# A change to a kernel

A Trainium2 kernel in Tile for eight cores. Each change is traced through the code before it is run; then its result is given, and at the end why.

## The inputs

From the reference program:

~~~python
kernel_name = 'mk_seq_preln_d1_jaxref_r4_bbcf32'
~~~

The reference program's inputs, by name, type and shape, before any split over the cores:

~~~text
L0_attn_x: bfloat16 [2, 2048, 512]
L0_attn_wq_w: bfloat16 [512, 512]
L0_attn_wq_b: bfloat16 [512]
L0_attn_wk_w: bfloat16 [512, 512]
L0_attn_wk_b: bfloat16 [512]
L0_attn_wkl_w: bfloat16 [512, 128]
L0_attn_wkl_b: bfloat16 [128]
L0_attn_wv_w: bfloat16 [512, 512]
L0_attn_wv_b: bfloat16 [512]
L0_attn_wvl_w: bfloat16 [512, 128]
L0_attn_wvl_b: bfloat16 [128]
L0_attn_upk_w: bfloat16 [16, 128, 32]
L0_attn_upk_b: bfloat16 [16, 32]
L0_attn_upv_w: bfloat16 [16, 128, 32]
L0_attn_upv_b: bfloat16 [16, 32]
L0_attn_wo_w: bfloat16 [512, 512]
L0_attn_wo_b: bfloat16 [512]
L0_ffn_gate_w: bfloat16 [8, 512]
L0_ffn_w_gate: bfloat16 [8, 512, 352]
L0_ffn_w_up: bfloat16 [8, 512, 352]
L0_ffn_w_down: bfloat16 [8, 352, 512]
L0_ffn_sw_gate: bfloat16 [512, 352]
L0_ffn_sw_up: bfloat16 [512, 352]
L0_ffn_sw_down: bfloat16 [352, 512]
~~~

## The kernel

This version passes the check below. Lines that stand in the diff are not repeated here, as marked.

~~~python
import concourse.bass as bass
import concourse.tile as tile
from concourse import mybir
from concourse.kernels.custom_comms.mesh import (
    tile_mesh_allgather_device,
    tile_mesh_alltoall_device,
)
F32 = mybir.dt.float32
F16 = mybir.dt.float16
BF16 = mybir.dt.bfloat16
ACT = mybir.ActivationFunctionType
ALU = mybir.AluOpType
AX = mybir.AxisListType
GROUPS = [list(range(8))]
NEG = -3.0e38
MASKV = -1.0e30
def input_shard_spec():
    hd = ("core_b", "hbm")
    return {
        "L0_attn_wq_w": (None, hd),
        "L0_attn_wq_b": (hd,),
        "L0_attn_upk_w": (hd, None, None),
        "L0_attn_upv_w": (hd, None, None),
        "L0_attn_upv_b": (hd, None),
    }
def kernel(tc, ins, outs):
    nc = tc.nc
    out = outs[0]
    A = lambda n: ins["L0_attn_" + n]
    Fi = lambda n: ins["L0_ffn_" + n]
# ... lines 31 to 36 stand in the diff
    with contextlib.ExitStack() as es:
# ... lines 38 to 72 stand in the diff
        for dc in range(4):
            nc.sync.dma_start(out=gw[:, dc, :], in_=Fi("gate_w")[:, dc * 128:(dc + 1) * 128].rearrange("e p -> p e"))
        xres = big.tile([128, 4, D], BF16, name="xres")
        for b in range(2):
            for j in range(4):
                nc.sync.dma_start(out=xres[64 * b:64 * b + 64, j, :],
                                  in_=xflat[bass.ds(pid * 64 + b * S + j * 512, 64), :])
        wob = cst.tile([128, D], BF16, name="wob")
        nc.sync.dma_start(out=wob[:], in_=A("wo_b")[:].unsqueeze(0).to_broadcast([128, D]))
        wg = big.tile([128, 4, NF], BF16, name="wg")
        wu = big.tile([128, 4, NF], BF16, name="wu")
        wd = big.tile([128, NCH, D], BF16, name="wd")
        for (t, rn, sn) in ((wg, "w_gate", "sw_gate"), (wu, "w_up", "sw_up")):
            for dc in range(4):
                nc.sync.dma_start(out=t[:, dc, 0:2816].rearrange("p (e f) -> p e f", e=8),
                                  in_=Fi(rn)[:, dc * 128:(dc + 1) * 128, :].rearrange("e p f -> p e f"))
            nc.sync.dma_start(out=t[:, :, 2816:3168], in_=Fi(sn)[:, :].rearrange("(c p) f -> p c f", p=128))
        nc.sync.dma_start(out=wd[:, 0:22, :],
                          in_=Fi("w_down")[:, :, :].rearrange("e f d -> (e f) d").rearrange("(c p) d -> p c d", p=128))
# ... lines 92 to 273 stand in the diff
        xbs = [big.tile([128, 2, D], F32, name="xb%d" % k, tag="ev", bufs=4) for k in range(2)]
        for j in range(4):
            nc.gpsimd.tensor_tensor(out=xbs[j // 2][:, j % 2, :], in0=xres[:, j, :], in1=wob[:], op=ALU.add)
        for j in range(4):
            px = ps1.tile([128, 512], F32, name="px", tag="p1")
            av = at[j][:].rearrange("p (b g) t -> p g b t", b=2)
            for g in range(4):
                atg = wk_pool.tile([128, 2, 64], F16, name="atg")
# ... lines 282 to 288 stand in the diff
                nc.tensor.transpose(pt[:, dc, :], xn[:, dc * 128:(dc + 1) * 128], ident[:])
            nc.vector.tensor_copy(out=x2T[:, :, j * 128:(j + 1) * 128], in_=pt[:])
            pl = ps1.tile([128, 512], F32, name="pl", tag="p1")
            for dc in range(4):
                nc.tensor.matmul(pl[:, 0:8], lhsT=x2T[:, dc, j * 128:(j + 1) * 128], rhs=gw[:, dc, :], start=dc == 0, stop=dc == 3)
            lg = wk_pool.tile([128, 8], F32, name="lg")
            nc.vector.tensor_tensor(out=lg[:], in0=pl[:, 0:8], in1=tieb[:], op=ALU.add)
            v8 = wk_pool.tile([128, 8], F32, name="v8")
            nc.vector.max(out=v8[:], in_=lg[:])
            msk = wk_pool.tile([128, 8], F32, name="msk")
            nc.vector.tensor_scalar(msk[:], lg[:], v8[:, 1:2], None, op0=ALU.is_ge)
            nv = wk_pool.tile([128, 1], F32, name="nv")
            nc.vector.tensor_scalar(nv[:], v8[:, 0:1], -1.0, None, op0=ALU.mult)
            ex = wk_pool.tile([128, 8], F32, name="ex")
            nc.scalar.activation(ex[:], lg[:], ACT.Exp, bias=nv[:], scale=1.0)
            em = wk_pool.tile([128, 8], F32, name="em")
            sm = wk_pool.tile([128, 1], F32, name="sm")
            nc.vector.tensor_tensor(out=em[:], in0=ex[:], in1=msk[:], op=ALU.mult)
            nc.vector.tensor_reduce(out=sm[:], in_=em[:], axis=AX.X, op=ALU.add)
            rsm = wk_pool.tile([128, 1], F32, name="rsm")
            nc.vector.reciprocal(rsm[:], sm[:])
            gt = wk_pool.tile([128, 128], F16, name="gt")
            nc.gpsimd.memset(gt[:], 0.0)
            nc.vector.tensor_scalar(gt[:, 0:8], em[:], rsm[:], None, op0=ALU.mult)
            nc.vector.memset(gt[:, 8:9], 1.0)
            pg = ps1.tile([128, 128], F16, name="pg", tag="p1")
# ... lines 315 to 322 stand in the diff
            cs = slice(c * 128, c * 128 + m)
            gu = ps2.tile([128, 2, 512], F32, name="gu", tag="p2")
            for k, wt in enumerate((wg, wu)):
                for dc in range(4):
                    nc.tensor.matmul(gu[:m, k, :], lhsT=wt[:, dc, cs], rhs=x2T[:, dc, :], start=dc == 0, stop=dc == 3)
            sg = wk_pool.tile([128, 512], F16, name="sg")
            nc.scalar.activation(sg[:m, :], gu[:m, 0, :], ACT.Silu)
            if c < 22:
                G = ps1.tile([128, 512], F32, name="G", tag="p1")
                nc.tensor.matmul(G[:m, :], lhsT=sel[:, cs], rhs=gT[:], start=True, stop=True)
                tt = wk_pool.tile([128, 512], F16, name="tt")
                nc.vector.tensor_tensor(out=tt[:m, :], in0=gu[:m, 1, :], in1=sg[:m, :], op=ALU.mult)
                nc.vector.tensor_tensor(out=hc(c)[0][:m, hc(c)[1], :], in0=G[:m, :], in1=tt[:m, :], op=ALU.mult)
# ... lines 336 to 342 stand in the diff
            yo = wk_pool.tile([128, 512], BF16, name="yo")
            nc.vector.tensor_tensor(out=yo[:], in0=py[:], in1=x1[:, j, :], op=ALU.add)
            for hf in range(2):
                fs = slice(256 * hf, 256 * hf + 256)
                ev = big.tile([128, 8, 256], BF16, name="ev", tag="ev", bufs=4)
                tile_mesh_allgather_device(tc, ev[:], yo[:, fs], "R p f -> S p R f", replica_groups=GROUPS)
                for b in range(2):
                    nc.sync.dma_start(out=out[b, j * 512:(j + 1) * 512, fs].rearrange("(r t) d -> t r d", t=64),
                                      in_=ev[64 * b:64 * b + 64, :, :])
~~~

## The check

Each version is built for the chip and then run in the instruction-level simulator with its race detector on. The run must end, and the outputs must be finite and agree with the reference within bounds. A version can fail by a data race, a semaphore race, a deadlock, NaN or inf, wrong values, a read of memory that it has not written, or a refusal by the build. The simulator fills memory that was never written with NaN and refuses most reads of bytes that still belong to an earlier tile. Tile gives a tile its slot at its first write; tiles of one tag take their slots in the order in which the code first writes them, while other ready work may be reordered; a deadlock over slots is found when the kernel is built. The race detector takes semaphore waits and drains, with what follows from them, as order. Queue order serves between TensorE's matmuls and transposes, except in the row-tile case below; on another engine it does not order a compute instruction's write after an earlier compute instruction's read, whatever the distance. It also counts as data races, when nothing orders them, two engines on one PSUM bank and 32-partition quadrant, reads included; two matmuls from different row tiles of one tiling mode into one bank and quadrant; and two Pool instructions in which different Q7 cores both read or both write the same 16 partitions, the cores being counted from each operand's start partition. A wait on an engine's compute instruction covers its earlier compute instructions. Most reads of SBUF or PSUM bytes last written under another tensor's name are refused, padding included.

## Change 1, to the kernel above

~~~diff
--- before.py
+++ after.py
@@ -31,6 +31,7 @@
     x = A("x")
     S, D, NF = 2048, 512, 3168
     NCH = 25
+    SC = 32.0 ** -0.5
     pid = nc.partition_id()
     xflat = x[:, :, :].rearrange("b s d -> (b s) d")
     import contextlib
@@ -38,35 +39,44 @@
         cst = es.enter_context(tc.sbuf_pool(name="cst", bufs=1))
         wk_pool = es.enter_context(tc.sbuf_pool(name="wk", bufs=2))
         big = es.enter_context(tc.sbuf_pool(name="big", bufs=1))
-        ppool = es.enter_context(tc.sbuf_pool(name="pp", bufs=2))
-        ps1 = es.enter_context(tc.psum_pool(name="ps1", bufs=2))
+        ppool = es.enter_context(tc.sbuf_pool(name="pp", bufs=4))
+        ps1 = es.enter_context(tc.psum_pool(name="ps1", bufs=3))
         ps2 = es.enter_context(tc.psum_pool(name="ps2", bufs=2))
         psO = es.enter_context(tc.psum_pool(name="psO", bufs=1))
-        xt = big.tile([128, 16, D], BF16, name="xt")
-        for c in range(4):
-            src = xflat[bass.ds((pid // 4) * S + c * 512, 512), :]
-            eng = nc.sync if c % 2 == 0 else nc.scalar
-            eng.dma_start(out=xt[:, 4 * c:4 * c + 4, :], in_=src.rearrange("(t p) d -> p t d", p=128))
-        wq = cst.tile([128, 4, 128], BF16, name="wq")
-        nc.scalar.dma_start(out=wq[:], in_=A("wq_w")[:, :].rearrange("(c p) o -> p c o", p=128))
-        bq = cst.tile([128, 1], BF16, name="bq")
-        nc.scalar.dma_start(out=bq[:], in_=A("wq_b")[:].unsqueeze(1))
         wlat = {}
         for n in ("k", "v"):
             wT = big.tile([128, 4, D], BF16, name="w%sT" % n, tag="ev", bufs=4)
             wn = big.tile([128, 4, D], BF16, name="w%sn" % n, tag="ev", bufs=4)
-            nc.sync.dma_start(out=wn[:], in_=A("w%s_w" % n)[:, :].rearrange("(c p) o -> p c o", p=128))
             wl = cst.tile([128, 4, 128], BF16, name="w%sl" % n)
-            nc.scalar.dma_start(out=wl[:], in_=A("w%sl_w" % n)[:, :].rearrange("(c p) o -> p c o", p=128))
             up = cst.tile([128, 4, 32], BF16, name="up%s" % n)
-            nc.scalar.dma_start(out=up[:], in_=A("up%s_w" % n)[:, :, :].rearrange("h l e -> l h e"))
             wlat[n] = (wn, wT, wl, up)
+        xt = big.tile([128, 16, D], BF16, name="xt")
+        wq = cst.tile([128, 4, 128], BF16, name="wq")
+        bq = cst.tile([128, 2], BF16, name="bq")
         bv = cst.tile([128, 4], BF16, name="bv")
-        nc.scalar.dma_start(out=bv[:], in_=A("wv_b")[:].rearrange("(c p) -> p c", p=128))
         bvl = cst.tile([128, 1], BF16, name="bvl")
-        nc.scalar.dma_start(out=bvl[:], in_=A("wvl_b")[:].unsqueeze(1))
         upvb = cst.tile([128, 1], BF16, name="upvb")
-        nc.scalar.dma_start(out=upvb[:], in_=A("upv_b")[:, :].rearrange("h e -> (h e)").unsqueeze(1))
+        def xload(eng, c):
+            src = xflat[bass.ds((pid // 4) * S + c * 512, 512), :]
+            eng.dma_start(out=xt[:, 4 * c:4 * c + 4, :], in_=src.rearrange("(t p) d -> p t d", p=128))
+        nc.sync.dma_start(out=wlat["k"][0][:], in_=A("wk_w")[:, :].rearrange("(c p) o -> p c o", p=128))
+        nc.scalar.dma_start(out=wlat["k"][2][:], in_=A("wkl_w")[:, :].rearrange("(c p) o -> p c o", p=128))
+        nc.scalar.dma_start(out=wlat["k"][3][:], in_=A("upk_w")[:, :, :].rearrange("h l e -> l h e"))
+        nc.gpsimd.memset(bq[:], 0.0)
+        xload(nc.sync, 0)
+        nc.scalar.dma_start(out=wq[:], in_=A("wq_w")[:, :].rearrange("(c p) o -> p c o", p=128))
+        nc.scalar.dma_start(out=wlat["v"][0][:], in_=A("wv_w")[:, :].rearrange("(c p) o -> p c o", p=128))
+        xload(nc.sync, 1)
+        for s in range(2):
+            nc.scalar.dma_start(out=bq[64 * s:64 * s + 32, :],
+                                in_=A("wq_b")[:].rearrange("(pr s e) -> s e pr", s=2, e=32)[s])
+        nc.scalar.dma_start(out=wlat["v"][2][:], in_=A("wvl_w")[:, :].rearrange("(c p) o -> p c o", p=128))
+        nc.scalar.dma_start(out=wlat["v"][3][:], in_=A("upv_w")[:, :, :].rearrange("h l e -> l h e"))
+        xload(nc.sync, 2)
+        xload(nc.sync, 3)
+        nc.sync.dma_start(out=bv[:], in_=A("wv_b")[:].rearrange("(c p) -> p c", p=128))
+        nc.sync.dma_start(out=bvl[:], in_=A("wvl_b")[:].unsqueeze(1))
+        nc.sync.dma_start(out=upvb[:], in_=A("upv_b")[:, :].rearrange("h e -> (h e)").unsqueeze(1))
         wo = cst.tile([128, 4, D], BF16, name="wo")
         nc.sync.dma_start(out=wo[:], in_=A("wo_w")[:, :].rearrange("(c p) o -> p c o", p=128))
         gw = cst.tile([128, 4, 8], BF16, name="gw")
@@ -92,182 +102,309 @@
         nc.sync.dma_start(out=wd[:, 22:24, :], in_=Fi("sw_down")[0:256, :].rearrange("(c p) d -> p c d", p=128))
         nc.sync.dma_start(out=wd[0:96, 24, :], in_=Fi("sw_down")[256:352, :])
         ident = cst.tile([128, 128], F16, name="ident")
+        identb = cst.tile([128, 128], BF16, name="identb")
         nc.gpsimd.memset(ident[:], 1.0)
         nc.gpsimd.affine_select(out=ident[:], in_=ident[:], pattern=[[1, 128]], base=0, channel_multiplier=-1,
                                 compare_op=ALU.is_equal, fill=0.0)
-        identb = cst.tile([128, 128], BF16, name="identb")
         nc.gpsimd.tensor_copy(out=identb[:], in_=ident[:])
         ones = cst.tile([128, 32], BF16, name="ones")
         nc.gpsimd.memset(ones[:], 1.0)
-        orow = cst.tile([128, 128], BF16, name="orow")
-        nc.gpsimd.memset(orow[:], 0.0)
-        for h in range(4):
-            nc.vector.memset(orow[32 * h:32 * h + 1, :], 1.0)
-        mask = cst.tile([128, 512], F32, name="mask")
-        nc.gpsimd.memset(mask[:], 0.0)
-        nc.gpsimd.affine_select(out=mask[:, 384:512], in_=mask[:, 384:512], pattern=[[-1, 128]], base=0,
-                                channel_multiplier=1, compare_op=ALU.is_ge, fill=MASKV)
-        mE = cst.tile([128, 4, 128], BF16, name="mE")
-        mM = cst.tile([128, 4, 128], BF16, name="mM")
-        nc.gpsimd.memset(mE[:], 0.0)
-        nc.gpsimd.memset(mM[:], 0.0)
-        for h in range(4):
-            hs = slice(32 * h, 32 * h + 32)
-            nc.gpsimd.affine_select(out=mE[hs], in_=mE[hs], pattern=[[-32, 4], [1, 128]], base=0, channel_multiplier=-1,
+        mhalf = cst.tile([128, 4], F32, name="mhalf")
+        nc.gpsimd.memset(mhalf[:], -0.5)
+        arow = cst.tile([128, 1], F32, name="arow")
+        nc.gpsimd.memset(arow[:], 0.0)
+        for s in range(2):
+            nc.gpsimd.memset(arow[64 * s + 32:64 * s + 33, :], 1.0)
+        mE = cst.tile([128, 2, 128], BF16, name="mE")
+        m1 = cst.tile([128, 2, 128], BF16, name="m1")
+        m2 = cst.tile([128, 2, 128], BF16, name="m2")
+        for t in (mE, m1, m2):
+            nc.gpsimd.memset(t[:], 0.0)
+        for s in range(2):
+            hs = slice(64 * s, 64 * s + 64)
+            nc.gpsimd.affine_select(out=mE[hs], in_=mE[hs], pattern=[[-64, 2], [1, 128]], base=0, channel_multiplier=-1,
                                     compare_op=ALU.not_equal, fill=1.0)
-            nc.gpsimd.affine_select(out=mM[hs], in_=mM[hs], pattern=[[-32, 4], [1, 128]], base=0, channel_multiplier=-1,
+            nc.gpsimd.affine_select(out=m2[hs], in_=m2[hs], pattern=[[-64, 2], [1, 128]], base=0, channel_multiplier=-1,
                                     compare_op=ALU.is_ge, fill=MASKV)
-        negm = []
-        for t in range(4):
-            nm = cst.tile([128, 128], BF16, name="negm%d" % t)
+            nc.gpsimd.affine_select(out=m1[hs], in_=m1[hs], pattern=[[64, 2], [-1, 128]], base=0, channel_multiplier=1,
+                                    compare_op=ALU.is_ge, fill=MASKV)
+        ngm = []
+        for t in range(2):
+            nm = cst.tile([128, 2, 2, 128], F16, name="ngm%d" % t)
             nc.gpsimd.memset(nm[:], 0.0)
-            negm.append(nm)
+            ngm.append(nm)
+        wqp = cst.tile([128, 4, 2, 128], BF16, name="wqp")
+        nc.gpsimd.memset(wqp[:], 0.0)
+        wkp = cst.tile([128, 4, 2, 128], F16, name="wkp")
+        nc.gpsimd.memset(wkp[:], 0.0)
+        wvo = cst.tile([128, 4, 128], F16, name="wvo")
+        Vx = big.tile([128, 16, 128], F16, name="V")
+        strips = lambda t: t[:].rearrange("p c r (s e) -> p (c r s) e", s=2)[:, :, 0:32]
+        nc.gpsimd.tensor_copy(out=strips(wqp), in_=wq[:].rearrange("p c (h e) -> p (c h) e", e=32))
+        bqf = cst.tile([128, 2], F32, name="bqf")
+        nc.gpsimd.tensor_scalar(bqf[:], bq[:], SC, None, op0=ALU.mult)
+        sel = cst.tile([128, NF], F16, name="sel")
+        tieb = cst.tile([128, 8], F32, name="tieb")
         eps = cst.tile([128, 1], F32, name="eps")
-        nc.gpsimd.memset(eps[:], 1e-5)
-        sel = cst.tile([128, NF], F16, name="sel")
-        nc.gpsimd.memset(sel[:], 1.0)
-        nc.gpsimd.affine_select(out=sel[:], in_=sel[:], pattern=[[1, NF]], base=0, channel_multiplier=-352,
-                                compare_op=ALU.is_ge, fill=0.0)
-        nc.gpsimd.affine_select(out=sel[:], in_=sel[:], pattern=[[-1, NF]], base=351, channel_multiplier=352,
-                                compare_op=ALU.is_ge, fill=0.0)
-        tieb = cst.tile([128, 8], F32, name="tieb")
-        nc.gpsimd.iota(tieb[:], pattern=[[1, 8]], base=0, channel_multiplier=0, allow_small_or_imprecise_dtypes=True)
-        nc.gpsimd.tensor_scalar(tieb[:], tieb[:], -1e-6, 0.0, op0=ALU.mult, op1=ALU.add)
-        wown = {}
-        for n in ("k", "v"):
+        def late_constants():
+            nc.gpsimd.memset(eps[:], 1e-5)
+            nc.gpsimd.memset(sel[:], 1.0)
+            nc.gpsimd.affine_select(out=sel[:], in_=sel[:], pattern=[[1, NF]], base=0, channel_multiplier=-352,
+                                    compare_op=ALU.is_ge, fill=0.0)
+            nc.gpsimd.affine_select(out=sel[:], in_=sel[:], pattern=[[-1, NF]], base=351, channel_multiplier=352,
+                                    compare_op=ALU.is_ge, fill=0.0)
+            nc.gpsimd.iota(tieb[:], pattern=[[1, 8]], base=0, channel_multiplier=0, allow_small_or_imprecise_dtypes=True)
+            nc.gpsimd.tensor_scalar(tieb[:], tieb[:], -1e-6, 0.0, op0=ALU.mult, op1=ALU.add)
+        def fold(n):
             wn, wT, wl, up = wlat[n]
             for oc in range(4):
                 pt = ps1.tile([128, 512], BF16, name="pt", tag="p1")
                 for dc in range(4):
                     nc.tensor.transpose(pt[:, dc * 128:(dc + 1) * 128], wn[:, dc, oc * 128:(oc + 1) * 128], identb[:])
-                nc.vector.tensor_copy(out=wT[:, oc, :], in_=pt[:])
-            pw = ps2.tile([128, 512], F32, name="pw", tag="p2")
+                if oc % 2 == 0:
+                    nc.vector.tensor_copy(out=wT[:, oc, :], in_=pt[:])
+                else:
+                    nc.scalar.copy(wT[:, oc, :], pt[:])
+            pw = ps1.tile([128, 512], F32, name="pw", tag="p1")
             for oc in range(4):
                 nc.tensor.matmul(pw[:], lhsT=wl[:, oc, :], rhs=wT[:, oc, :], start=oc == 0, stop=oc == 3)
             wlT = cst.tile([128, D], F16, name="wl%sT" % n)
             nc.scalar.copy(wlT[:], pw[:])
-            pw2 = ps2.tile([128, 512], F32, name="pw2", tag="p2")
+            pw2 = ps1.tile([128, 512], F32, name="pw2", tag="p1")
             for dc in range(4):
                 nc.tensor.matmul(pw2[:, dc * 128:(dc + 1) * 128], lhsT=wlT[:, dc * 128:(dc + 1) * 128],
                                  rhs=up[:].rearrange("p h e -> p (h e)"), start=True, stop=True)
-            wo_n = cst.tile([128, 4, 128], F16, name="wown%s" % n)
-            nc.scalar.copy(wo_n[:].rearrange("p c o -> p (c o)"), pw2[:])
-            wown[n] = wo_n
-        pb = ps1.tile([128, 512], F32, name="pb", tag="p1")
-        for oc in range(4):
-            nc.tensor.matmul(pb[:, 0:1], lhsT=wlat["v"][2][:, oc, :], rhs=bv[:, oc:oc + 1], start=oc == 0, stop=oc == 3)
-        bvl2 = cst.tile([128, 1], F16, name="bvl2")
-        nc.vector.tensor_tensor(out=bvl2[:], in0=pb[:, 0:1], in1=bvl[:], op=ALU.add)
-        pb2 = ps1.tile([128, 512], F32, name="pb2", tag="p1")
-        nc.tensor.matmul(pb2[:, 0:1], lhsT=wlat["v"][3][:].rearrange("p h e -> p (h e)"), rhs=bvl2[:], start=True, stop=True)
+            if n == "k":
+                nc.vector.tensor_copy(out=strips(wkp), in_=pw2[:].rearrange("p (g e) -> p g e", e=32))
+            else:
+                nc.vector.tensor_copy(out=wvo[:].rearrange("p c o -> p (c o)"), in_=pw2[:])
         bvo = cst.tile([128, 1], F32, name="bvo")
-        nc.vector.tensor_tensor(out=bvo[:], in0=pb2[:, 0:1], in1=upvb[:], op=ALU.add)
-        bqf = cst.tile([128, 1], F32, name="bqf")
-        nc.vector.tensor_copy(out=bqf[:], in_=bq[:])
-        def layernorm(xin, xn_out, stat_src=None):
-            st = wk_pool.tile([128, 6], F32, name="st")
-            nc.vector.bn_stats(out=st[:], in_=xin)
-            mv = wk_pool.tile([128, 2], F32, name="mv")
-            nc.vector.bn_aggr(out=mv[:], in_=st[:])
-            sd = wk_pool.tile([128, 1], F32, name="sd")
-            nc.scalar.activation(sd[:], mv[:, 1:2], ACT.Sqrt, bias=eps[:], scale=1.0)
-            rs = wk_pool.tile([128, 1], F32, name="rs")
-            nc.vector.reciprocal(rs[:], sd[:])
-            nc.vector.tensor_scalar(xn_out, xin, mv[:, 0:1], rs[:], op0=ALU.subtract, op1=ALU.mult)
-        xnT = big.tile([128, 4, S], F16, name="xnT")
-        qT = big.tile([128, S], F16, name="qT")
-        kT = big.tile([128, S], F16, name="kT")
-        V = big.tile([128, 16, 128], F16, name="V")
-        SC = 32.0 ** -0.5
+        def vbias():
+            pb = ps1.tile([128, 512], F32, name="pb", tag="p1")
+            for oc in range(4):
+                nc.tensor.matmul(pb[:, 0:1], lhsT=wlat["v"][2][:, oc, :], rhs=bv[:, oc:oc + 1], start=oc == 0, stop=oc == 3)
+            bvl2 = cst.tile([128, 1], F16, name="bvl2")
+            nc.vector.tensor_tensor(out=bvl2[:], in0=pb[:, 0:1], in1=bvl[:], op=ALU.add)
+            pb2 = ps1.tile([128, 512], F32, name="pb2", tag="p1")
+            nc.tensor.matmul(pb2[:, 0:1], lhsT=wlat["v"][3][:].rearrange("p h e -> p (h e)"), rhs=bvl2[:], start=True, stop=True)
+            nc.vector.tensor_tensor(out=bvo[:], in0=pb2[:, 0:1], in1=upvb[:], op=ALU.add)
+        def norm_stats(src, nt):
+            st = wk_pool.tile([128, 4, 6], F32, name="st")
+            mv = wk_pool.tile([128, 4, 2], F32, name="mv")
+            for t in range(nt):
+                nc.vector.bn_stats(out=st[:, t, :], in_=src(t))
+            for t in range(nt):
+                nc.vector.bn_aggr(out=mv[:, t, :], in_=st[:, t, :])
+            ve = wk_pool.tile([128, 4], F32, name="ve")
+            nc.gpsimd.tensor_scalar(ve[:, :nt], mv[:, :nt, 1], 1e-5, None, op0=ALU.add)
+            rs = wk_pool.tile([128, 4], F32, name="rs")
+            nc.gpsimd.tensor_tensor(out=rs[:, :nt], in0=ve[:, :nt], in1=mhalf[:, :nt], op=ALU.pow)
+            return mv, rs
+        xnTs, qg, kc = [], [], []
         for c in range(4):
+            xnTs.append(big.tile([128, 4, 512], F16, name="xnT%d" % c))
+            kc.append(big.tile([128, 2, 512], F16, name="kc%d" % c))
+            for u in range(2):
+                qg.append(big.tile([128, 2, 256], F16, name="qg%d" % (2 * c + u)))
+        def ln(c):
+            mv, rs = norm_stats(lambda t: xt[:, 4 * c + t, :], 4)
             for t in range(4):
-                i = 4 * c + t
-                xn = wk_pool.tile([128, D], F16, name="xn")
-                layernorm(xt[:, i, :], xn[:])
+                xn = wk_pool.tile([128, D], F16, name="xn", bufs=4)
+                nc.vector.tensor_scalar(xn[:], xt[:, 4 * c + t, :], mv[:, t, 0:1], rs[:, t:t + 1],
+                                        op0=ALU.subtract, op1=ALU.mult)
                 pt = ps1.tile([128, 4, 128], F16, name="pt2", tag="p1")
                 for dc in range(4):
                     nc.tensor.transpose(pt[:, dc, :], xn[:, dc * 128:(dc + 1) * 128], ident[:])
-                nc.vector.tensor_copy(out=xnT[:, :, i * 128:(i + 1) * 128], in_=pt[:])
-            sl = slice(c * 512, (c + 1) * 512)
-            pq = ps2.tile([128, 512], F32, name="pq", tag="p2")
-            for dc in range(4):
-                nc.tensor.matmul(pq[:], lhsT=wq[:, dc, :], rhs=xnT[:, dc, sl], start=dc == 0, stop=dc == 3)
-            nc.vector.tensor_scalar(qT[:, sl], pq[:], bqf[:], SC, op0=ALU.add, op1=ALU.mult)
-            pk = ps2.tile([128, 512], F32, name="pk", tag="p2")
-            for dc in range(4):
-                nc.tensor.matmul(pk[:], lhsT=wown["k"][:, dc, :], rhs=xnT[:, dc, sl], start=dc == 0, stop=dc == 3)
-            nc.scalar.copy(kT[:, sl], pk[:])
+                nc.scalar.copy(xnTs[c][:, :, t * 128:(t + 1) * 128], pt[:])
+        def proj(c):
+            xc = xnTs[c]
+            pk = ps2.tile([128, 2, 512], F32, name="pk", tag="p2")
+            for pr in range(2):
+                for dc in range(4):
+                    nc.tensor.matmul(pk[:, pr, :], lhsT=wkp[:, dc, pr, :], rhs=xc[:, dc, :], start=dc == 0, stop=dc == 3)
+            nc.scalar.activation(kc[c][:], pk[:], ACT.Identity, bias=arow[:], scale=1.0)
+            pq = ps2.tile([128, 2, 512], F32, name="pq", tag="p2")
+            for pr in range(2):
+                for dc in range(4):
+                    nc.tensor.matmul(pq[:, pr, :], lhsT=wqp[:, dc, pr, :], rhs=xc[:, dc, :], start=dc == 0, stop=dc == 3)
+            for u in range(2):
+                for pr in range(2):
+                    nc.scalar.activation(qg[2 * c + u][:, pr, :], pq[:, pr, 256 * u:256 * u + 256], ACT.Identity,
+                                         bias=bqf[:, pr:pr + 1], scale=SC)
             pv = ps1.tile([128, 4, 128], F32, name="pv", tag="p1")
             for t in range(4):
-                i = 4 * c + t
-                for dc in range(4):
-                    nc.tensor.matmul(pv[:, t, :], lhsT=xnT[:, dc, i * 128:(i + 1) * 128], rhs=wown["v"][:, dc, :],
+                for dc in range(4):
+                    nc.tensor.matmul(pv[:, t, :], lhsT=xc[:, dc, t * 128:(t + 1) * 128], rhs=wvo[:, dc, :],
                                      start=dc == 0, stop=dc == 3)
-            nc.scalar.copy(V[:, 4 * c:4 * c + 4, :], pv[:])
-        at = []
-        for j in range(4):
-            negmT = wk_pool.tile([128, 512], BF16, name="negmT", tag="negmT", bufs=2)
-            for t in range(4):
-                i = 4 * j + t
-                mx = wk_pool.tile([128, 4, 4], F32, name="mx")
-                for c in range(j + 1):
-                    w = 512 if c < j else 128 * (t + 1)
+            nc.scalar.copy(Vx[:, 4 * c:4 * c + 4, :], pv[:])
+        mxs = {}
+        def p1_banks(g):
+            for t in range(2):
+                i = 2 * g + t
+                for c in range(i // 4 + 1):
+                    for pr in range(2):
+                        yield ("p1", g, t, c, pr)
+            yield ("fin", g)
+        def p1_bank(g, t, c, pr):
+            i = 2 * g + t
+            if (g, t) not in mxs:
+                mxs[(g, t)] = wk_pool.tile([128, 4, 4], F32, name="mx", tag="mx", bufs=4)
+            mx = mxs[(g, t)]
+            last = c == i // 4
+            w = 128 * (i % 4 + 1) if last else 512
+            ss = []
+            for s in range(2):
+                hs = slice(64 * s, 64 * s + 64)
+                s1 = ps1.tile([128, 512], F32, name="s1", tag="p1")
+                ss.append(s1)
+                nc.tensor.matmul(s1[:, :w], lhsT=qg[g][hs, pr, t * 128:(t + 1) * 128], rhs=kc[c][hs, pr, 0:w],
+                                 start=True, stop=not last)
+            if last:
+                for half in range(2):
+                    for s in range(2):
+                        hs = slice(64 * s, 64 * s + 64)
+                        nc.tensor.matmul(ss[s][:, w - 128:w], lhsT=mE[hs, half, :], rhs=m1[hs, half, :],
+                                         start=False, stop=half == 1)
+            for s in range(2):
+                nc.vector.tensor_reduce(out=mx[:, 2 * pr + s, c:c + 1], in_=ss[s][:, :w], axis=AX.X, op=ALU.max)
+        def p1_fin(g):
+            nm = ngm[g % 2]
+            for t in range(2):
+                ncol = (2 * g + t) // 4 + 1
+                nc.vector.tensor_reduce(out=nm[:, t, :, :].rearrange("p r (s e) -> p (r s) e", s=2)[:, :, 32],
+                                        in_=mxs[(g, t)][:, :, :ncol], axis=AX.X, op=ALU.max, negate=True)
+            pt = ps1.tile([128, 2, 256], F32, name="ptm", tag="p1")
+            for pr in range(2):
+                nc.tensor.matmul(pt[:, pr, :], lhsT=ident[:], rhs=qg[g][:, pr, :], start=True, stop=False)
+                for t in range(2):
+                    nc.tensor.matmul(pt[:, pr, t * 128:(t + 1) * 128], lhsT=nm[:, t, pr, :], rhs=ident[:],
+                                     start=False, stop=t == 1)
+            nc.scalar.copy(qg[g][:], pt[:])
+        Ps, ORs = {}, {}
+        def p2_scores(g, kp, pr):
+            diag = kp == g
+            s2 = ps2.tile([128, 2, 512], F32, name="s2", tag="p2")
+            w = 384 if diag else 512
+            for u in range(2):
+                kb = 2 * kp + u
+                q0 = 128 if diag and u == 1 else 0
+                for s in range(2):
+                    hs = slice(64 * s, 64 * s + 64)
+                    nc.tensor.matmul(s2[:, s, 256 * u:256 * u + 256 - q0],
+                                     lhsT=kc[kb // 4][hs, pr, (kb % 4) * 128:(kb % 4 + 1) * 128],
+                                     rhs=qg[g][hs, pr, q0:256], start=True, stop=not diag)
+                if diag:
+                    for half in range(2):
+                        for s in range(2):
+                            hs = slice(64 * s, 64 * s + 64)
+                            nc.tensor.matmul(s2[:, s, 256 * u:256 * u + 128], lhsT=mE[hs, half, :], rhs=m2[hs, half, :],
+                                             start=False, stop=half == 1)
+            P = ppool.tile([128, 2, 512], BF16, name="P")
+            nc.scalar.activation(P[:, :, :w], s2[:, :, :w], ACT.Exp)
+            Ps[(g, kp, pr)] = P
+        def p2_values(g, kp):
+            if kp == 0:
+                ORs[g] = psO.tile([128, 2, 256], F32, name="OR", tag="OR")
+            OR = ORs[g]
+            for u in range(2):
+                kb = 2 * kp + u
+                q0 = 128 if kp == g and u == 1 else 0
+                for o in range(2):
                     for h in range(4):
                         hs = slice(32 * h, 32 * h + 32)
-                        s1 = ps1.tile([128, 512], F32, name="s1", tag="p1")
-                        nc.tensor.matmul(s1[:, :w], lhsT=qT[hs, i * 128:(i + 1) * 128],
-                                         rhs=kT[hs, c * 512:c * 512 + w], start=True, stop=True)
-                        if c < j:
-                            nc.vector.tensor_reduce(out=mx[:, h, c:c + 1], in_=s1[:, :w], axis=AX.X, op=ALU.max)
-                        else:
-                            junk = wk_pool.tile([128, 512], BF16, name="junk")
-                            nc.vector.tensor_tensor_reduce(
-                                out=junk[:, :w], in0=s1[:, :w], in1=mask[:, 512 - w:512], scale=1.0, scalar=NEG,
-                                op0=ALU.add, op1=ALU.max, accum_out=mx[:, h, c:c + 1])
-                nc.vector.tensor_reduce(out=negm[t][:].rearrange("p (h r) -> p h r", r=32)[:, :, 0],
-                                        in_=mx[:, :, :j + 1], axis=AX.X, op=ALU.max, negate=True)
-                pt = ps1.tile([128, 128], BF16, name="ptm", tag="p1")
-                nc.tensor.transpose(pt[:], negm[t][:], identb[:])
-                nc.vector.tensor_copy(out=negmT[:, t * 128:(t + 1) * 128], in_=pt[:])
-            O = psO.tile([128, 512], F32, name="O", tag="O")
-            R = psO.tile([128, 512], F32, name="R", tag="R")
-            nkb = 4 * j + 4
-            for kb in range(nkb):
-                off = max(0, kb - 4 * j) * 128
-                w = 512 - off
-                P = ppool.tile([128, 4, 512], BF16, name="P")
-                for hp in range(2):
-                    s2 = ps2.tile([128, 2, 512], F32, name="s2", tag="p2")
-                    for hh in range(2):
-                        h = 2 * hp + hh
-                        hs = slice(32 * h, 32 * h + 32)
-                        nc.tensor.matmul(s2[:, hh, :w], lhsT=kT[hs, kb * 128:(kb + 1) * 128],
-                                         rhs=qT[hs, j * 512 + off:j * 512 + 512], start=True, stop=False)
-                        nc.tensor.matmul(s2[:, hh, :w], lhsT=orow[hs, :], rhs=negmT[hs, off:512],
-                                         start=False, stop=kb < 4 * j)
-                        if kb >= 4 * j:
-                            for r in range(4):
-                                nc.tensor.matmul(s2[:, hh, 0:128], lhsT=mE[hs, r, :], rhs=mM[hs, r, :],
-                                                 start=False, stop=r == 3)
-                    nc.scalar.activation(P[:, 2 * hp:2 * hp + 2, :w], s2[:, :, :w], ACT.Exp)
-                for h in range(4):
-                    hs = slice(32 * h, 32 * h + 32)
-                    nc.tensor.matmul(O[hs, off:512], lhsT=V[:, kb, hs], rhs=P[:, h, :w], start=kb == 0, stop=kb == nkb - 1,
-                                     tile_position=(0, 32 * h))
-                for h in range(4):
-                    hs = slice(32 * h, 32 * h + 32)
-                    nc.tensor.matmul(R[hs, off:512], lhsT=ones[:], rhs=P[:, h, :w], start=kb == 0, stop=kb == nkb - 1,
-                                     tile_position=(0, 32 * h))
-            rc = wk_pool.tile([128, 512], F32, name="rc", bufs=2)
-            nc.vector.reciprocal(rc[:], R[:])
-            an = wk_pool.tile([128, 512], F32, name="an", bufs=2)
-            nc.vector.tensor_tensor(out=an[:], in0=O[:], in1=rc[:], op=ALU.mult)
-            snd = wk_pool.tile([128, 8, 64], F16, name="snd", bufs=2)
-            nc.gpsimd.tensor_scalar(snd[:].rearrange("p r t -> p (r t)"), an[:], bvo[:], 0.0, op0=ALU.add, op1=ALU.add)
+                        P = Ps[(g, kp, h // 2)]
+                        nc.tensor.matmul(OR[hs, o, q0:256], lhsT=Vx[:, kb, hs] if o == 0 else ones[:],
+                                         rhs=P[:, h % 2, 256 * u:256 * u + 256 - q0], start=kb == 0 and o == 0,
+                                         stop=kb == 2 * g + 1, tile_position=(0, 32 * h), skip_group_check=True)
+        snds, at = {}, {}
+        def p2_fin(g):
+            OR = ORs[g]
+            j = g // 2
+            rc = wk_pool.tile([128, 256], F32, name="rc")
+            nc.vector.reciprocal(rc[:], OR[:, 1, :])
+            an = wk_pool.tile([128, 256], F32, name="an")
+            nc.vector.tensor_tensor(out=an[:], in0=OR[:, 0, :], in1=rc[:], op=ALU.mult)
+            if j not in snds:
+                snds[j] = wk_pool.tile([128, 8, 64], F16, name="snd")
+            u = g % 2
+            nc.gpsimd.tensor_scalar(snds[j][:, 4 * u:4 * u + 4, :].rearrange("p r t -> p (r t)"), an[:], bvo[:], 0.0,
+                                    op0=ALU.add, op1=ALU.add)
+        def exchange(j):
             aj = big.tile([128, 8, 64], F16, name="at%d" % j)
-            tile_mesh_alltoall_device(tc, aj[:], snd[:], replica_groups=GROUPS)
-            at.append(aj)
-        x1 = big.tile([128, 4, D], F32, name="x1", tag="xnT")
+            tile_mesh_alltoall_device(tc, aj[:], snds[j][:], replica_groups=GROUPS)
+            at[j] = aj
+        def do_p1(items):
+            for it in items:
+                if it[0] == "p1":
+                    p1_bank(*it[1:])
+                else:
+                    p1_fin(it[1])
+        pend = []
+        def flush():
+            while pend:
+                p2_values(*pend.pop(0))
+        def weave(g, items):
+            items = list(items)
+            n = g + 1
+            for kp in range(n):
+                a, b = len(items) * kp // n, len(items) * (kp + 1) // n
+                mid = (a + b) // 2
+                do_p1(items[a:mid])
+                for pr in range(2):
+                    p2_scores(g, kp, pr)
+                do_p1(items[mid:b])
+                flush()
+                pend.append((g, kp))
+        E = mybir.EngineType
+        with tc.manual_schedule(engines={E.PE, E.Activation, E.DVE}):
+            fold("k")
+            ln(0)
+            fold("v")
+            vbias()
+            proj(0)
+            ln(1)
+            do_p1(p1_banks(0))
+            proj(1)
+            weave(0, p1_banks(1))
+            ln(2)
+            flush()
+            p2_fin(0)
+            late_constants()
+            weave(1, p1_banks(3))
+            proj(2)
+            flush()
+            p2_fin(1)
+        exchange(0)
+        with tc.manual_schedule(engines={E.PE, E.Activation, E.DVE}):
+            ln(3)
+            weave(3, p1_banks(5))
+            proj(3)
+            flush()
+            p2_fin(3)
+            weave(5, p1_banks(7))
+            flush()
+            p2_fin(5)
+            weave(7, p1_banks(6))
+            flush()
+            p2_fin(7)
+            weave(6, p1_banks(4))
+            flush()
+            p2_fin(6)
+        exchange(3)
+        with tc.manual_schedule(engines={E.PE, E.Activation, E.DVE}):
+            weave(4, p1_banks(2))
+            flush()
+            p2_fin(4)
+        exchange(2)
+        with tc.manual_schedule(engines={E.PE, E.Activation, E.DVE}):
+            weave(2, [])
+            flush()
+            p2_fin(2)
+        exchange(1)
+        def layernorm(xin, xn_out):
+            mv, rs = norm_stats(lambda t: xin, 1)
+            nc.vector.tensor_scalar(xn_out, xin, mv[:, 0, 0:1], rs[:, 0:1], op0=ALU.subtract, op1=ALU.mult)
+        x1 = big.tile([128, 4, D], F32, name="x1", tag="xt2")
         x2T = big.tile([128, 4, 512], F16, name="x2T")
         gT = big.tile([128, 512], F16, name="gT")
         nc.gpsimd.memset(gT[:], 0.0)
@@ -282,7 +419,7 @@
                 nc.gpsimd.tensor_copy(out=atg[:], in_=av[:, g, :, :])
                 nc.tensor.matmul(px[:], lhsT=atg[:].rearrange("p b t -> p (b t)"), rhs=wo[:, g, :], start=g == 0, stop=g == 3)
             nc.vector.tensor_tensor(out=x1[:, j, :], in0=px[:], in1=xbs[j // 2][:, j % 2, :], op=ALU.add)
-            xn = wk_pool.tile([128, D], F16, name="xn2", tag="xn")
+            xn = wk_pool.tile([128, D], F16, name="xn2", tag="xn", bufs=4)
             layernorm(x1[:, j, :], xn[:])
             pt = ps1.tile([128, 4, 128], F16, name="pt3", tag="p1")
             for dc in range(4):
@@ -315,8 +452,8 @@
             nc.tensor.transpose(pg[:], gt[:], ident[:])
             nc.vector.tensor_copy(out=gT[:, j * 128:(j + 1) * 128], in_=pg[:])
         hTs = [big.tile([128, 16, 512], F16, name="hTa", tag="xt")]
-        for n in ("qT", "kT", "V"):
-            hTs.append(big.tile([128, 4, 512], F16, name="hT" + n, tag=n))
+        for n in range(3):
+            hTs.append(big.tile([128, 4, 512], F16, name="hTb%d" % n, tag="xnT%d" % n))
         hc = lambda c: (hTs[0], c) if c < 16 else (hTs[1 + (c - 16) // 4], (c - 16) % 4)
         for c in range(NCH):
             m = 128 if c < 24 else 96
@@ -336,7 +473,7 @@
             else:
                 nc.vector.tensor_tensor(out=hc(c)[0][:m, hc(c)[1], :], in0=gu[:m, 1, :], in1=sg[:m, :], op=ALU.mult)
         for j in range(4):
-            py = psO.tile([128, 512], F32, name="py", tag="O" if j % 2 == 0 else "R")
+            py = psO.tile([128, 512], F32, name="py", tag="OR")
             for c in range(NCH):
                 m = 128 if c < 24 else 96
                 nc.tensor.matmul(py[:], lhsT=hc(c)[0][:m, hc(c)[1], j * 128:(j + 1) * 128], rhs=wd[:m, c, :], start=c == 0, stop=c == NCH - 1)
~~~

### Trace

**Step 1. The diff, hunk by hunk.**
- Hunk 1 adds the constant `SC`.
- Hunk 2 sets `pp` to bufs=4 and `ps1` to bufs=3. It reorders the loads, makes `bq` [128,2] and fills it by memset plus two strip DMAs.
- Hunk 3 pads heads into 64-row strips (`wqp`, `wkp`), with masks `mE`, `m1`, `m2` and max rows `ngm`. It splits `xnT`, q and k into `xnTs`, `kc`, `qg`, and merges O and R into one `OR` bank. It adds `norm_stats` with Pool `pow`, weaves the work under `manual_schedule` in the order g = 0, 1, 3, 5, 7, 6, 4, 2, keeps `snds[j]`, and moves `x1` to tag "xt2".
- Hunk 4 gives `xn2` bufs=4.
- Hunk 5 puts `hTb` on tags `xnT0` to `xnT2`.
- Hunk 6 puts `py` on tag "OR".

**Step 2. PSUM space.** Tag p1 takes 3 slots of one bank. Tag p2 takes 2 slots of [128,2,512] F32, which is 4 banks. `OR`, [128,2,256] F32, is 2048 bytes, one bank. The total is 3 + 4 + 1 = 8 banks, exactly full.

**Step 3. `bq` and the padded weights.** Does an unwritten row of `bq` reach `bqf`? `nc.gpsimd.memset(bq[:], 0.0)` covers all 128 rows, and the DMAs then fill rows 0-31 and 64-95. For `wqp`, `strips` gives 4·2·2 = 16 groups of 32, matching the 16 `(c h)` groups of `wq`. `wkp` is zeroed, then filled from `pw2` in 16 groups. Rows 32 and 96 of q are therefore 0. Those rows of k become 1 through `bias=arow[:]`. Nothing is unwritten here.

**Step 4. Row tiles in the score matmuls.** Can s=0 (rows 0-63) and s=1 (rows 64-127) meet in one bank? In `p1_bank` each s has its own `s1` tile. In `p2_scores` the output is `s2[:, s, ...]`, and 512 F32 is one bank, so s picks the bank. The mask matmuls keep the same split: `ss[s]` and `s2[:, s, ...]`. They stay apart.

**Step 5. Masks.** `mE` is 1 where q = p + 64r. `m1` keeps 64r − k + p ≥ 0, meaning q ≥ k. `m2` keeps q − 64r − p ≥ 0, the same rule transposed. On a diagonal pair, u=0 masks columns 0-127. For u=1 with q0=128, columns 256-383 are written and masked, and `w = 384` reads just those. The values are sound.

**Step 6. Accumulation bits.** `ptm` finishes the pr=0 group before pr=1 starts, so the second start spoils no open group. In `OR`, kb=0 has `start=kb == 0 and o == 0` for each h, on that head's own quadrant. By the Trainium skill's PSUM page, this clears the whole bank for that quadrant, so the following o=1 matmul without start finds clear bits and overwrites. Later kb accumulate. All use K=128, one row tile. This is correct.

**Step 7. `P` and `OR` slots.** In weave(3), kp=1 writes two `P` while kp=0's two are pending: four live, four slots. `flush()` then consumes the older pair. `OR` is written for g only after the previous g's `p2_fin`, because every weave is followed by `flush()` and `p2_fin` before the next weave's first values. These slots turn over. `mx` has four slots against at most two tiles for each g, finished by `p1_fin`.

**Step 8. SBUF total, bytes per partition.**
- `big`: ev 16384, xt 16384, xres 4096, wg and wu 50688, wd 25600, V 4096, xnT 16384, kc 8192, qg 8192, at 4096, x1 8192, x2T 4096, gT 1024. Sum 167424.
- `cst` comes to about 26784, `pp` to 8192, `wk` to about 18560.
- The total is about 220960.

The active 224 KiB is 229376, so it fits there. Against 208 KiB (212992), which leaves out 16 KiB of descriptor scratch, it is about 8 KB over. The printed lines issue no DMA from Pool, and they do not show whether this build reserves that scratch. A refusal for space stays possible, not certain.

**Step 9. `snd` slots.** The line is `snds[j] = wk_pool.tile([128, 8, 64], F16, name="snd")`, with `wk` at bufs=2. The default tag follows the name: `tag="xnT%d" % n` later reuses tiles that were given only `name="xnT%d"`. So the four `snds` share two slots. Does the order of g let that pass?
- `p2_fin(0)` first writes snds[0]. `p2_fin(1)` completes it, and `exchange(0)` reads it.
- `p2_fin(3)`, j=1: first write of snds[1], second slot. Its other half is g=2, the last of all.
- `p2_fin(5)`, j=2: first write of snds[2]. It takes snds[0]'s slot once `exchange(0)` is done. Its other half is g=4.
- `p2_fin(7)`, j=3: first write of snds[3]. Both slots are held, by snds[1] until `exchange(1)` and by snds[2] until `exchange(2)`.

So the Pool `tensor_scalar` of `p2_fin(7)` must wait for `exchange(2)`, which needs `p2_fin(4)`.

**Step 10. Can `p2_fin(4)` overtake?** Pool is outside `engines={E.PE, E.Activation, E.DVE}`, so its ready work may be reordered, and snds[2] already has its slot. But the input of `p2_fin(4)` is `an`, also two slots.
- an(7) is written by DVE and held until its reader, the blocked Pool write into `snds[3]`.
- an(6) takes the other slot. Its reader also writes `snds[3]`, a tile with no slot.
- an(4) needs a third slot. Its DVE `tensor_tensor` cannot be placed, so `p2_fin(4)`'s Pool write has no input.

The circle is: snds[3] waits for the release of snds[2], which needs an(4), which waits for an(7) or an(6), which wait for snds[3]. Freeing snds[1] instead needs g=2, which comes after an(4) in the same tag. Reordering on Pool opens no way out, and if Pool keeps program order the circle is shorter still.

**Step 11. Remaining places.** `py` on one `OR` slot only serialises. `hTb` on `xnT0` to `xnT2` is 4096 bytes on 4096, after the last reads by `proj`. `rs` uses ALU `pow` on Pool with SBUF operands; on that op's legality there the Trainium skill does not say. The `arow` memsets start at partitions 32 and 96 after the full memset, and Tile tracks the overlapping write.

**Step 12. Weighing.** The slot circle in steps 9 and 10 follows from printed lines alone and holds on every schedule, since three `snd` tiles must live at once in two slots. The space question of step 8 would come out as a refusal, but rests on a reservation not shown. The forecast is a deadlock over slots, found when the kernel is built.

Verdict before the run: it deadlocks (chance of passing: 4 in 100).

### Result

The version was refused by the build.

~~~text
ValueError: Not enough space for pool "pp" with 8 kb per partition, max_allocated=0 in MemoryType.SB. There was 0.0625 kb per partition left
Pool allocated at kernel.py:49
~~~

## Trying a fix

Step 8 found this shortage, and the message settles its open point: `pp` asks 8 KiB, 64 bytes remain, so 8128 are missing. `x1` on "xt2" tipped it. Dead `kc` and `xnT3` slots can return 12288 bytes, which also pay for the third `snd` slot of steps 9 and 10.

~~~diff
--- before.py
+++ after.py
@@ -326,5 +326,5 @@
             nc.vector.tensor_tensor(out=an[:], in0=OR[:, 0, :], in1=rc[:], op=ALU.mult)
             if j not in snds:
-                snds[j] = wk_pool.tile([128, 8, 64], F16, name="snd")
+                snds[j] = wk_pool.tile([128, 8, 64], F16, name="snd", bufs=3)
             u = g % 2
             nc.gpsimd.tensor_scalar(snds[j][:, 4 * u:4 * u + 4, :].rearrange("p r t -> p (r t)"), an[:], bvo[:], 0.0,
@@ -405,6 +405,6 @@
             mv, rs = norm_stats(lambda t: xin, 1)
             nc.vector.tensor_scalar(xn_out, xin, mv[:, 0, 0:1], rs[:, 0:1], op0=ALU.subtract, op1=ALU.mult)
-        x1 = big.tile([128, 4, D], F32, name="x1", tag="xt2")
-        x2T = big.tile([128, 4, 512], F16, name="x2T")
+        x1 = [big.tile([128, D], F32, name="x1%d" % k, tag="kc%d" % k) for k in range(4)]
+        x2T = big.tile([128, 4, 512], F16, name="x2T", tag="xnT3")
         gT = big.tile([128, 512], F16, name="gT")
         nc.gpsimd.memset(gT[:], 0.0)
@@ -419,7 +419,7 @@
                 nc.gpsimd.tensor_copy(out=atg[:], in_=av[:, g, :, :])
                 nc.tensor.matmul(px[:], lhsT=atg[:].rearrange("p b t -> p (b t)"), rhs=wo[:, g, :], start=g == 0, stop=g == 3)
-            nc.vector.tensor_tensor(out=x1[:, j, :], in0=px[:], in1=xbs[j // 2][:, j % 2, :], op=ALU.add)
+            nc.vector.tensor_tensor(out=x1[j][:], in0=px[:], in1=xbs[j // 2][:, j % 2, :], op=ALU.add)
             xn = wk_pool.tile([128, D], F16, name="xn2", tag="xn", bufs=4)
-            layernorm(x1[:, j, :], xn[:])
+            layernorm(x1[j][:], xn[:])
             pt = ps1.tile([128, 4, 128], F16, name="pt3", tag="p1")
             for dc in range(4):
@@ -479,5 +479,5 @@
                 nc.tensor.matmul(py[:], lhsT=hc(c)[0][:m, hc(c)[1], j * 128:(j + 1) * 128], rhs=wd[:m, c, :], start=c == 0, stop=c == NCH - 1)
             yo = wk_pool.tile([128, 512], BF16, name="yo")
-            nc.vector.tensor_tensor(out=yo[:], in0=py[:], in1=x1[:, j, :], op=ALU.add)
+            nc.vector.tensor_tensor(out=yo[:], in0=py[:], in1=x1[j][:], op=ALU.add)
             for hf in range(2):
                 fs = slice(256 * hf, 256 * hf + 256)
~~~

The new tags return 8192 and 4096 bytes and the third `snd` slot takes 1024, so 3136 bytes should remain after `pp`. Every reader of `kc` and `xnT3` precedes the new writers and needs nothing from them. `snds[3]` can take the slot of `snds[0]` after `exchange(0)`. The refusal stopped everything later, so a hidden fault may show: the overlapping Pool memsets of `arow`, which start at different partitions, or the Pool `pow`. Chance of passing: 66 in 100.

The patched version passed the check.

The run confirms that the space now suffices and that nothing else in the patched version fails the check; it was not run on a chip. The patch cures the fault: `x1` and `x2T` reuse bytes whose readers are done. It adds an order: `x1[0]` and `x1[1]` must wait for the reads of `kc` in `weave(2, [])`. No run tested `bufs=3` on `snd` alone. The forecast's risks, `arow` and `pow`, did not show.

## Why change 1 failed

The rule that decides is in the Trainium skill's SBUF page: 224 KiB less 16 KiB of DMA-descriptor scratch leaves about 208 KiB per partition.

`ppool` did not grow: two slots of [128, 4, 512] BF16 and four of [128, 2, 512] BF16 both take 8192 bytes. `big` grew by 16384, from 151040 to 167424. Half of that is `x1`. The other half is `qT` and `kT`, 4096 each, against `qg` and `kc`, 8192 each. Before the change `tag="xnT"` kept `x1` free of charge.

On a chip. The build refuses this version, so no program exists and nothing reaches a chip.

The trace in hindsight. Step 8 reached the fault and step 12 ranked it away. Step 8 formed 220960 bytes against 212992, 7968 over, then doubted the limit because the printed lines issue no DMA from Pool and "do not show whether this build reserves that scratch". The SBUF page's size table subtracts the scratch on trn2 without condition, so that absence was no reason for doubt.

The sums recount correctly: 167424, 26784, 18560 and 8192. They leave 224 bytes before `pp`, where the build found 64. No printed line names the other 160, but the agreement is close enough to fix the limit.

Step 12 took the `snd` circle of steps 9 and 10 to be what the build meets. The build stopped on space, so no run shows whether that circle would have deadlocked. The order of g does keep three `snd` tiles live in two slots, and the patched version gives `snd` three. Step 12's forecast was wrong in its ranking.

To carry over. When a change moves a tile to a new tag or pads tiles, add every pool per partition and compare the sum with 208 KiB, scratch taken off. An overrun of several KiB there is a refusal to forecast, not a possibility to set aside.
